# A change to a kernel

A Trainium2 kernel in Tile. Each change is traced through the code before it is run; then its result is given, and at the end why.

## The inputs

The reference program's inputs, by name, type and shape:

~~~text
x: float32 [3125, 256]
src: int32 [53125]
dst: int32 [53125]
edge_weight: float32 [53125]
L0_gnn_W0: float32 [128, 256]
L0_gnn_b0: float32 [128]
L0_gnn_W1: float32 [128, 128]
L0_gnn_b1: float32 [128]
L0_mix_wq: float32 [256, 256]
L0_mix_wk: float32 [256, 256]
L0_mix_wv: float32 [256, 256]
L0_mix_wo: float32 [256, 256]
L0_mix_bo: float32 [256]
L0_mix_ln_k_g: float32 [64]
L0_mix_ln_k_b: float32 [64]
L0_mix_ln_v_g: float32 [64]
L0_mix_ln_v_b: float32 [64]
L0_ffn_gate_w: float32 [256, 8]
L0_ffn_gate_b: float32 [8]
L0_ffn_w1: float32 [8, 256, 1024]
L0_ffn_b1: float32 [8, 1024]
L0_ffn_w2: float32 [8, 1024, 256]
L0_ffn_b2: float32 [8, 256]
~~~

## The kernel

This version passes the check below. Parts that the changes do not touch are left out, as marked.

~~~python
from contextlib import ExitStack
import concourse.bass as bass
import concourse.tile as tile
from concourse import mybir
from concourse.masks import make_identity
from concourse._compat import with_exitstack
FP = mybir.dt.float32
BF = mybir.dt.bfloat16
I32 = mybir.dt.int32
AF = mybir.ActivationFunctionType
ALU = mybir.AluOpType
AX = mybir.AxisListType
PSUM = bass.MemoryType.PSUM
P = 128
N = 3125
D = 256
HD = 128
NE = 53125
NT = 25
NP = NT * P
LAST = N - (NT - 1) * P
SW = 512
STRIPS = [(0, 4), (4, 4), (8, 4), (12, 4), (16, 4), (20, 3), (23, 2)]
EL = 125
EK = NE // EL
EW = 5
NWIN = EK // EW
DUMP = NP * NP
GR = 5
NG = N // GR
GC = 125
NC = NG // GC
SLOT = 128
CA = NP // P
GP = GR * CA
GB = 16
NEXP = 8
CAP = 489
CT = [(j * P, min(P, CAP - j * P)) for j in range((CAP + P - 1) // P)]
F = 1024
FC = F // P
XROWS = NEXP * CAP
FAR = 1 << 20
XW = 2 * D + 2
EPS = 1e-5
FMAX = 3.4028234663852886e38
def rows_all(ap, offset, n):
    return bass.AP(tensor=ap.tensor, offset=ap.offset + offset, ap=[[0, P], [1, n]])
@with_exitstack
def gps_layer(ctx: ExitStack, tc: tile.TileContext, a: dict, out: bass.AP):
    nc = tc.nc
    adj = nc.dram_tensor("adj", [NP * NP + EW * P, 1], FP, kind="Internal").ap()
    keys = nc.dram_tensor("keys", [NE], FP, kind="Internal").ap()
    xbuf = nc.dram_tensor("xbuf", [XROWS, XW], FP, kind="Internal").ap()
    adj_rows = adj[0 : NP * NP].rearrange("(c r) one -> c (r one)", r=NP)
    const = ctx.enter_context(tc.tile_pool(name="const", bufs=1))
    keep = ctx.enter_context(tc.tile_pool(name="keep", bufs=1))
    small = ctx.enter_context(tc.tile_pool(name="small", bufs=3))
    ps_acc = ctx.enter_context(tc.tile_pool(name="ps_acc", bufs=4, space=PSUM))
    ps_mm = ctx.enter_context(tc.tile_pool(name="ps_mm", bufs=2, space=PSUM))
    def acc():
        return ps_acc.tile([P, SW], FP, tag="acc", name="acc")
    mm_pools = [ps_mm]
    def mm():
        mm_pools.append(mm_pools.pop(0))
        return mm_pools[-1].tile([P, SW], FP, tag="mm", name="mm")
    ident = const.tile([P, P], FP)
    make_identity(nc, ident)
    eps_t = const.tile([P, 1], FP)
    nc.vector.memset(eps_t, EPS)
    xa = keep.tile([P, NT, D], FP, tag="xa", name="xa")
    xn = keep.tile([P, NT, D], FP, tag="xn", name="xn")
    def load_tiles(dst, src, t0, t1):
        full = min(t1, NT - 1)
        if full > t0:
            nc.scalar.dma_start(
                dst[:, t0:full, :], src[t0 * P : full * P, :].rearrange("(t p) d -> p t d", p=P)
            )
        if t1 == NT:
            nc.scalar.dma_start(dst[:LAST, NT - 1, :], src[(NT - 1) * P : N, :])
    def inv_sqrt(dst, var, nt):
        v = small.tile([P, 4], FP, tag="nv", name="nv")[:, :nt]
        h = small.tile([P, 4], I32, tag="nh", name="nh")[:, :nt]
        t = small.tile([P, 4], FP, tag="nt", name="nt")[:, :nt]
        nc.vector.tensor_scalar(v, var, EPS, None, op0=ALU.add)
        nc.vector.tensor_scalar(h, v.bitcast(I32), 1, None, op0=ALU.arith_shift_right)
        nc.vector.tensor_scalar(
            dst.bitcast(I32), h, -1.0, float(0x5F3759DF), op0=ALU.mult, op1=ALU.add
        )
        for _ in range(3):
            nc.vector.scalar_tensor_tensor(t, dst, -0.5, dst, op0=ALU.mult, op1=ALU.mult)
            nc.vector.tensor_tensor(t, t, v, ALU.mult)
            nc.vector.scalar_tensor_tensor(dst, t, 1.5, dst, op0=ALU.add, op1=ALU.mult)
    def layer_norm(dst, src, nt):
        mv = small.tile([P, 4, 2], FP, tag="mv", name="mv")
        for j in range(nt):
            st = small.tile([P, 6], FP, tag="st", name="st")
            nc.vector.bn_stats(st, src[:, j, :])
            nc.vector.bn_aggr(mv[:, j, :], st)
        rs = small.tile([P, 4], FP, tag="rs", name="rs")
        nc.scalar.activation(rs[:, :nt], mv[:, :nt, 1], AF.Sqrt, bias=eps_t, scale=1.0)
        nc.vector.reciprocal(rs[:, :nt], rs[:, :nt])
        for j in range(nt):
# ... lines 104 to 106 left out
            )
    def transposed(dst, src, nt):
        for d in range(2):
            pt = mm()
            for j in range(nt):
                nc.tensor.transpose(
                    pt[:, j * P : (j + 1) * P], src[:, j, d * P : (d + 1) * P], ident
                )
            nc.scalar.copy(dst[:, d, : nt * P], pt[:, : nt * P])
    def softmax(dst, src, nt, w):
        mx = small.tile([P, 4], FP, tag="mx", name="mx")
# ... lines 118 to 122 left out
        sm = small.tile([P, 4], FP, tag="sm", name="sm")
# ... lines 124 to 128 left out
    def general():
        with ExitStack() as ph:
            build = ph.enter_context(tc.tile_pool(name="g_build", bufs=1))
            wide = ph.enter_context(tc.tile_pool(name="g_wide", bufs=4))
            junk = ph.enter_context(tc.tile_pool(name="g_junk", bufs=2))
            win = ph.enter_context(tc.tile_pool(name="g_win", bufs=4))
            zero = build.tile([P, NP], FP)
            nc.vector.memset(zero, 0.0)
            def key_of(dst, t_src, t_dst):
                ri = build.tile([EL, EK], I32, tag="ri", name="ri")
                ci = build.tile([EL, EK], I32, tag="ci", name="ci")
                nc.sync.dma_start(ri, t_src)
                nc.sync.dma_start(ci, t_dst)
                rf = build.tile([EL, EK], FP, tag="rf", name="rf")
                cf = build.tile([EL, EK], FP, tag="cf", name="cf")
                nc.vector.tensor_copy(rf, ri)
                nc.vector.tensor_copy(cf, ci)
                nc.vector.scalar_tensor_tensor(
                    dst, cf, float(NP), rf, op0=ALU.mult, op1=ALU.add
                )
            key_f = build.tile([EL, EK], FP)
            key_of(key_f, a["src"], a["dst"])
            nc.sync.dma_start(keys.rearrange("(p k) -> p k", k=EK), key_f)
            key_c = build.tile([EL, EK], FP)
            key_of(key_c, a["src_c"], a["dst_c"])
            di = build.tile([EL, EK], I32)
# ... lines 155 to 158 left out
            to_dump = build.tile([EL, EK], FP)
            nc.vector.tensor_copy(to_dump, di)
            nc.vector.tensor_sub(to_dump, to_dump, key_c)
            ei = build.tile([EL, EW * EL], I32)
            nc.gpsimd.iota(ei, pattern=[[1, EW * EL]], base=0, channel_multiplier=-1)
            later = build.tile([EL, EW * EL], BF)
            nc.vector.tensor_scalar(later, ei, 0.0, None, op0=ALU.is_gt)
            sums = build.tile([EL, EK], FP)
            idx = build.tile([EL, EK], I32)
# ... lines 168 to 172 left out
            def window(w):
                kb = wide.tile([P, EW * EL], FP, tag="kb", name="kb")
                vb = wide.tile([P, EW * EL], FP, tag="vb", name="vb")
                nc.sync.dma_start(kb, rows_all(keys, w * EW * EL, EW * EL))
                nc.sync.dma_start(vb, rows_all(a["edge_weight"], w * EW * EL, EW * EL))
                seen = win.tile([EL, EW], FP, tag="seen", name="seen")
                for j in range(EW):
# ... lines 180 to 182 left out
                    jk = junk.tile([EL, EW * EL], FP, tag="jk", name="jk")
# ... lines 184 to 188 left out
                    jb = junk.tile([EL, EW * EL], BF, tag="jb", name="jb")
# ... lines 190 to 214 left out
    g_pool = att_scope.enter_context(tc.tile_pool(name="g_pool", bufs=1, side="right"))
    att = att_scope.enter_context(tc.tile_pool(name="att", bufs=1, side="right"))
    g = g_pool.tile([P, NT, HD], FP)
    xnT = att.tile([P, 2, NP], FP)
    w_kv = att.tile([P, 2, 2 * D], FP)
    w_q = att.tile([P, 2, D], FP)
    w_o = att.tile([P, 2, D], FP)
    ln_g = att.tile([P, 8, 64], FP)
    ln_b = att.tile([P, 8, 64], FP)
    b_o = att.tile([P, D], FP)
    kvT = att.tile([P, 2, P], FP)
    kvo = att.tile([P, 2, D], FP)
    w_mix = att.tile([P, 2, D], FP)
    with ExitStack() as ph:
        build = ph.enter_context(tc.tile_pool(name="build", bufs=1))
        early = ExitStack()
        find = early.enter_context(tc.tile_pool(name="find", bufs=1))
        prep = early.enter_context(tc.tile_pool(name="prep", bufs=NC))
        tab_i = find.tile([EL, EK + 1], I32)
        tab = find.tile([EL, EK + 2], FP)
# ... lines 235 to 240 left out
        fi = find.tile([P, 1], I32)
        nc.gpsimd.iota(fi, pattern=[[0, 1]], base=0, channel_multiplier=EK)
        ti = find.tile([P, NG], I32)
        nc.gpsimd.iota(ti, pattern=[[GR, NG]], base=0, channel_multiplier=0)
        gi = find.tile([P, NC], I32)
        nc.gpsimd.iota(gi, pattern=[[GR * GC, NC]], base=0, channel_multiplier=GR)
        si = find.tile([P, P], I32)
        nc.gpsimd.iota(si, pattern=[[1, P]], base=0, channel_multiplier=0)
        thr = find.tile([P, NG], FP)
        nc.vector.tensor_copy(thr, ti)
        g_thr = build.tile([P, NC], FP)
        nc.vector.tensor_copy(g_thr, gi)
        steps_f = build.tile([P, P], FP)
        nc.vector.tensor_copy(steps_f, si)
        ones_f = find.tile([P, EK], FP)
# ... lines 256 to 259 left out
        part = find.tile([EL, NG], FP)
# ... lines 261 to 264 left out
        start = find.tile([GC, NC], FP)
        lt = find.tile([GC, EK], FP)
        first = find.tile([GC, NC], FP)
# ... lines 268 to 277 left out
        some = find.tile([GC, NC], FP)
# ... lines 279 to 284 left out
        start_i = find.tile([GC, NC], I32)
# ... lines 286 to 289 left out
        weights = a["edge_weight"].rearrange("(e one) -> e one", one=1)
        edge = build.tile([P, 4, NG], FP)
        matched = find.tile([GC, NC], FP)
        runs = []
        for c in range(NC):
            q = prep.tile([GC, 4, SLOT], FP, tag="q", name="q")
            ends = prep.tile([GC, 2, SLOT], I32, tag="ends", name="ends")
# ... lines 297 to 311 left out
        for c, (q, ends) in enumerate(runs):
            cut = prep.tile([GC, 2, SLOT], I32, tag="cut", name="cut")
# ... lines 314 to 324 left out
            hit = prep.tile([GC, SLOT], FP, tag="hit", name="hit")
# ... lines 326 to 339 left out
        total = mm()
        nc.tensor.matmul(total[:1, :NC], ones_f[:GC, 0:1], matched, start=True, stop=True)
        found = find.tile([1, 1], FP)
        nc.vector.tensor_reduce(found, total[:1, :NC], AX.X, ALU.add)
        found_i = keep.tile([1, 1], I32, tag="found", name="found")
        nc.vector.tensor_copy(found_i, found)
        early.close()
        ps_b = ph.enter_context(tc.tile_pool(name="ps_b", bufs=2, space=PSUM))
        sel = ph.enter_context(tc.tile_pool(name="sel", bufs=3))
        stage = ph.enter_context(tc.tile_pool(name="stage", bufs=2))
        def batch(g0):
            ng = min(GB, NG - g0)
            row, blk, cell, val = (edge[:, i, g0 : g0 + ng, None] for i in range(4))
            in_row = sel.tile([P, GB, GR], FP, tag="in_row", name="in_row")[:, :ng]
# ... lines 354 to 358 left out
            in_blk = sel.tile([P, GB, CA], FP, tag="in_blk", name="in_blk")[:, :ng]
# ... lines 360 to 363 left out
            lhs = sel.tile([P, GB, GR, CA], FP, tag="lhs", name="lhs")[:, :ng]
            nc.vector.tensor_tensor(
                lhs, in_row[:, :, :, None].to_broadcast([P, ng, GR, CA]),
                in_blk[:, :, None, :].to_broadcast([P, ng, GR, CA]), ALU.mult,
            )
            rhs = sel.tile([P, GB, P], FP, tag="rhs", name="rhs")[:, :ng]
# ... lines 370 to 373 left out
            st = stage.tile([P, GB, P], FP, tag="st", name="st_rows")
            for j0 in range(0, ng, 4):
                nj = min(4, ng - j0)
                k = g0 // 4 + j0 // 4
                p = ps_b.tile([P, SW], FP, tag="b", name="b") if k % 3 == 2 else acc()
                for j in range(nj):
                    nc.tensor.matmul(
                        p[:GP, j * P : (j + 1) * P], lhs[:, j0 + j], rhs[:, j0 + j],
                        start=True, stop=True,
                    )
                nc.scalar.copy(
                    st[:GP, j0 : j0 + nj, :],
                    p[:GP, : nj * P].rearrange("p (g b) -> p g b", b=P),
                )
            rows = adj[g0 * GP * P : (g0 + ng) * GP * P, :].rearrange(
                "(g p b) one -> p g (b one)", p=GP, b=P
            )
            nc.sync.dma_start(rows[:112], st[:112, :ng, :])
            nc.sync.dma_start(rows[112:GP], st[112:GP, :ng, :])
        nc.scalar.dma_start(w_kv, a["wkv"].rearrange("(c p) n -> p c n", p=P))
        nc.scalar.dma_start(w_q, a["wq"].rearrange("(c p) n -> p c n", p=P))
        nc.scalar.dma_start(w_o, a["woT"].rearrange("(c p) n -> p c n", p=P))
        nc.scalar.dma_start(b_o, rows_all(a["bo"], 0, D))
        for i, (gain, bias) in enumerate((("ln_k_g", "ln_k_b"), ("ln_v_g", "ln_v_b"))):
            for dst, name in ((ln_g, gain), (ln_b, bias)):
                v = a[name]
                nc.scalar.dma_start(
                    dst[:, 4 * i : 4 * i + 4, :],
                    bass.AP(tensor=v.tensor, offset=v.offset, ap=[[0, P], [0, 4], [1, 64]]),
                )
        nc.vector.memset(kvT, 0.0)
        for w in range(0, NG, GB):
            batch(w)
    found_v = nc.values_load(found_i[0:1, 0:1], min_val=0, max_val=NE)
    with tc.If(found_v < NE):
        general()
    w0T = const.tile([P, 2, HD], FP)
    nc.sync.dma_start(w0T, a["w0T"].rearrange("(c p) n -> p c n", p=P))
    w1T = const.tile([P, HD], FP)
    nc.sync.dma_start(w1T, a["w1T"])
    b0 = const.tile([P, 1], FP)
    nc.sync.dma_start(b0, a["b0"].rearrange("(p one) -> p one", one=1))
    b1 = const.tile([P, HD], FP)
    nc.sync.dma_start(b1, rows_all(a["b1"], 0, HD))
    gate_w = const.tile([P, 2, NEXP], FP)
    nc.sync.dma_start(gate_w, a["gate_w"].rearrange("(c p) n -> p c n", p=P))
    gate_b = const.tile([P, NEXP], FP)
    nc.sync.dma_start(gate_b, rows_all(a["gate_b"], 0, NEXP))
    f_b1 = const.tile([P, NEXP, FC], FP)
    nc.sync.dma_start(f_b1, a["f_b1"].rearrange("p (e f) -> p e f", f=FC))
    ones = const.tile([P, P], FP)
    nc.vector.memset(ones, 1.0)
    gate_c = const.tile([P, 2, NEXP], FP)
    pm = mm()
    for d in range(2):
        nc.tensor.matmul(pm[:, :NEXP], ones, gate_w[:, d, :], start=(d == 0), stop=(d == 1))
    nc.vector.scalar_tensor_tensor(
        gate_c, pm[:, None, :NEXP].to_broadcast([P, 2, NEXP]), -1.0 / D, gate_w,
        op0=ALU.mult, op1=ALU.add,
    )
    ri = const.tile([P, P], I32)
    nc.gpsimd.iota(ri, pattern=[[1, P]], base=0, channel_multiplier=-1)
    upto = const.tile([P, P], FP)
    nc.vector.tensor_scalar(upto, ri, 0.0, None, op0=ALU.is_ge)
    pi = const.tile([P, NEXP], I32)
    nc.gpsimd.iota(pi, pattern=[[-1, NEXP]], base=NEXP, channel_multiplier=0)
    rev = const.tile([P, NEXP], FP)
    nc.vector.tensor_copy(rev, pi)
    qi = const.tile([1, NEXP], I32)
    nc.gpsimd.iota(qi, pattern=[[CAP, NEXP]], base=-1, channel_multiplier=0)
    run = const.tile([P, NEXP], FP)
    nc.vector.memset(run, 0.0)
    nc.vector.tensor_copy(run[:1, :], qi)
    tok = const.tile([P, NT], I32)
    nc.gpsimd.iota(tok, pattern=[[P, NT]], base=0, channel_multiplier=1)
    s_idx = const.tile([P, NT], I32)
    gnn = ctx.enter_context(ExitStack())
    hold = gnn.enter_context(tc.tile_pool(name="hold", bufs=1))
    apool = gnn.enter_context(tc.tile_pool(name="apool", bufs=4))
    zpool = gnn.enter_context(tc.tile_pool(name="zpool", bufs=2))
    kvp = att_scope.enter_context(tc.tile_pool(name="kvp", bufs=2, side="right"))
    hT = hold.tile([P, 2, NP], FP)
    nc.vector.memset(hT[:, :, N:], 0.0)
    empty = hold.tile([P, XW], FP)
    nc.vector.memset(empty, 0.0)
    nc.vector.memset(empty[:, 2 * D + 1 : 2 * D + 2].bitcast(I32), NP)
    n = NEXP * CAP // P
    nc.gpsimd.dma_start(
        xbuf[: n * P, :].rearrange("(p t) d -> p t d", p=P),
        empty[:, None, :].to_broadcast([P, n, XW]),
    )
    nc.gpsimd.dma_start(xbuf[n * P :, :], empty[: NEXP * CAP - n * P, :])
    CH = 5
    def spmm(s, stationary, n, between=lambda i: None):
        t0, nt = STRIPS[s]
        c0, w = t0 * P, min(nt * P, N - t0 * P)
        ps = [acc() for _ in range(n)]
        for q in range(NT // CH):
            at = apool.tile([P, CH, SW], FP, tag="at", name="at")
            r0, full = q * CH * P, min(CH, (N - q * CH * P) // P)
            nc.sync.dma_start(
                at[:, :full, :w],
                adj_rows[r0 : r0 + full * P, c0 : c0 + w].rearrange("(c p) r -> p c r", p=P),
            )
            if full < CH:
                nc.sync.dma_start(at[:LAST, full, :w], adj_rows[r0 + full * P : N, c0 : c0 + w])
            for i in range(CH):
                c = q * CH + i
                k = P if c < NT - 1 else LAST
                for d in range(n):
                    nc.tensor.matmul(
                        ps[d][:, :w], stationary(c, d)[:k], at[:k, i, :w],
                        start=(c == 0), stop=(c == NT - 1),
                    )
            between(s * (NT // CH) + q)
        return ps
    ps_kv = att_scope.enter_context(tc.tile_pool(name="ps_kv", bufs=1, space=PSUM))
    pk = [ps_kv.tile([P, P], FP, tag=f"kv{hp}", name=f"pk{hp}") for hp in range(2)]
    def kv_tile(t):
        pkv = mm()
        for d in range(2):
            nc.tensor.matmul(
                pkv, xnT[:, d, t * P : (t + 1) * P], w_kv[:, d, :],
                start=(d == 0), stop=(d == 1),
            )
        p3 = pkv.rearrange("p (h d) -> p h d", d=64)
        mean = small.tile([P, 8], FP, tag="kmean", name="kmean")
        nc.vector.tensor_reduce(mean, p3, AX.X, ALU.add)
        nc.vector.tensor_scalar_mul(mean, mean, 1.0 / 64.0)
        kv = kvp.tile([P, 8, 64], FP, tag="kv", name="kv")
# ... lines 504 to 506 left out
        sq = kvp.tile([P, 8, 64], FP, tag="sq", name="sq")
        nc.scalar.activation(sq, kv, AF.Square, scale=0.125)
        rs = small.tile([P, 8], FP, tag="krs", name="krs")
        nc.vector.tensor_reduce(rs, sq, AX.X, ALU.add)
        nc.scalar.activation(rs, rs, AF.Sqrt, bias=eps_t, scale=1.0)
# ... lines 512 to 516 left out
        for hp in range(2):
# ... lines 518 to 520 left out
            )
    def mix_weights():
        for hp in range(2):
            for s in range(2):
# ... lines 525 to 530 left out
        for i in range(2):
# ... lines 532 to 537 left out
            nc.vector.tensor_copy(w_mix[:, i, :], p[:, :D])
    def mix_tiles(t0, nt):
        p = mm()
        for j in range(nt):
# ... lines 542 to 556 left out
    steps += [lambda t=t: mix_tiles(t, min(2, NT - t)) for t in range(0, NT, 2)]
    def beside(i):
        if i < len(steps) and steps[i]:
            steps[i]()
    for s, (t0, nt) in enumerate(STRIPS):
        c0, w = t0 * P, min(nt * P, N - t0 * P)
        ps = spmm(s, lambda c, d: xn[:, c, d * P : (d + 1) * P], 2, beside)
        nc.vector.tensor_copy(hT[:, 0, c0 : c0 + w], ps[0][:, :w])
        nc.scalar.copy(hT[:, 1, c0 : c0 + w], ps[1][:, :w])
        pg = mm()
        for j in range(nt):
            for d in range(2):
                nc.tensor.matmul(
                    pg[:, j * HD : (j + 1) * HD],
                    hT[:, d, c0 + j * P : c0 + (j + 1) * P], w0T[:, d, :],
                    start=(d == 0), stop=(d == 1),
                )
        nc.vector.tensor_copy(
            g[:, t0 : t0 + nt, :], pg[:, : nt * HD].rearrange("p (t d) -> p t d", d=HD)
        )
    late = keep.tile([P, NT, D], FP, tag="xn", name="late")
    s0, h_hi = late[:, :, :HD], late[:, :, HD:]
    def padded(p, t0, nt, func, **how):
        w = min(nt * P, N - t0 * P)
        zT = zpool.tile([P, SW], FP, tag="zT", name="zT")
        if w < nt * P:
            nc.vector.memset(zT[:, w : nt * P], 0.0)
        nc.scalar.activation(zT[:, :w], p[:, :w], func, **how)
        return zT
    for s, (t0, nt) in enumerate(STRIPS):
        (p,) = spmm(s, lambda c, d: g[:, c, :], 1, lambda i: beside(i + len(STRIPS) * NT // CH))
        zT = padded(p, t0, nt, AF.Identity, bias=b0, scale=1.0)
        pz = mm()
        for j in range(nt):
            nc.tensor.transpose(
                pz[:, j * P : (j + 1) * P], zT[:, j * P : (j + 1) * P], ident
            )
        softmax(
            s0[:, t0 : t0 + nt, :], pz[:, : nt * P].rearrange("p (t d) -> p t d", d=HD), nt, HD
        )
        lo = zpool.tile([P, 4, HD], FP, tag="lo", name="lo")
        for j in range(0, nt, 2):
            m = min(2, nt - j)
            t = t0 + j
            pt = mm()
            for i in range(m):
                for d in range(2):
                    nc.tensor.transpose(
                        pt[:, i * D + d * P : i * D + (d + 1) * P],
                        hT[:, d, (t + i) * P : (t + i + 1) * P], ident,
                    )
            h3 = pt[:, : m * D].rearrange("p (t d) -> p t d", d=D)
            nc.scalar.copy(h_hi[:, t : t + m, :], h3[:, :, HD:])
            nc.vector.tensor_tensor(
                lo[:, j : j + m, :], h3[:, :, :HD], s0[:, t : t + m, :], ALU.add
            )
        nc.scalar.activation(lo[:, :nt, :], lo[:, :nt, :], AF.Tanh)
        x = xa[:, t0 : t0 + nt, :HD]
        nc.vector.tensor_tensor(x, x, lo[:, :nt, :], ALU.add)
    att_scope.close()
    mm_pools.append(ctx.enter_context(tc.tile_pool(name="ps_m2", bufs=2, space=PSUM)))
    wts = ctx.enter_context(tc.tile_pool(name="wts", bufs=2, side="right"))
    def expert_weights(e):
        w1 = wts.tile([P, 2, F], FP, tag="w1", name="w1")
        nc.scalar.dma_start(w1, a["f_w1"][e].rearrange("(c p) f -> p c f", p=P))
        w2 = wts.tile([P, FC, D], FP, tag="w2", name="w2")
        nc.scalar.dma_start(w2, a["f_w2"][e].rearrange("(c p) d -> p c d", p=P))
        b2 = wts.tile([P, D], FP, tag="b2", name="b2")
        nc.scalar.dma_start(b2, rows_all(a["f_b2"], e * D, D))
        return w1, w2, b2
    ahead = [expert_weights(e) for e in range(2)]
    strip = gnn.enter_context(tc.tile_pool(name="strip", bufs=2))
    rpool = gnn.enter_context(tc.tile_pool(name="rpool", bufs=3))
    for s, (t0, nt) in enumerate(STRIPS):
        tiles = slice(t0, t0 + nt)
        def st(tag):
            return small.tile([P, 4, NEXP], FP, tag=tag, name=tag)[:, :nt, :]
        def st1(tag):
            return small.tile([P, 4], FP, tag=tag, name=tag)[:, :nt]
        def wide_(v):
            return v[:, :, None].to_broadcast([P, nt, NEXP])
        rows = rpool.tile([P, 4, XW], FP, tag="rows", name="rows")[:, :nt, :]
        x = rows[:, :, D : 2 * D]
        nc.scalar.copy(x[:, :, :HD], xa[:, tiles, :HD])
        nc.gpsimd.tensor_copy(rows[:, :, 2 * D + 1].bitcast(I32), tok[:, tiles])
        stats = small.tile([P, 4, 2, 6], FP, tag="stats", name="stats")
        for j in range(nt):
            nc.vector.bn_stats(stats[:, j, 0, :], x[:, j, :HD])
        (p,) = spmm(s, lambda c, d: s0[:, c, :], 1)
        zT = padded(p, t0, nt, AF.Copy)
        pz = mm()
        for j in range(nt):
            nc.tensor.matmul(
                pz[:, j * HD : (j + 1) * HD], zT[:, j * P : (j + 1) * P], w1T,
                start=True, stop=True,
            )
        s1 = strip.tile([P, 4, HD], FP, tag="s1", name="s1")[:, :nt, :]
        nc.vector.tensor_tensor(
            s1, pz[:, : nt * HD].rearrange("p (t d) -> p t d", d=HD),
            b1[:, None, :].to_broadcast([P, nt, HD]), ALU.add,
        )
        mx = st1("mx1")
        nc.vector.tensor_reduce(mx, s1, AX.X, ALU.max, negate=True)
        sm = st1("sm1")
        for j in range(nt):
            nc.scalar.activation(
                s1[:, j, :], s1[:, j, :], AF.Exp, bias=mx[:, j : j + 1], scale=1.0,
                accum_out=sm[:, j : j + 1],
            )
        nc.vector.reciprocal(sm, sm)
        for j in range(nt):
            nc.vector.scalar_tensor_tensor(
                s1[:, j, :], s1[:, j, :], sm[:, j : j + 1], h_hi[:, t0 + j, :],
                op0=ALU.mult, op1=ALU.add,
            )
        nc.scalar.activation(s1, s1, AF.Tanh)
        nc.vector.tensor_tensor(x[:, :, HD:], xa[:, tiles, HD:], s1, ALU.add)
        xT = strip.tile([P, 2, SW], FP, tag="xT", name="xT")
        transposed(xT, x, nt)
        pg = mm()
        for j in range(nt):
            for d in range(2):
                nc.tensor.matmul(
                    pg[:, j * NEXP : (j + 1) * NEXP], xT[:, d, j * P : (j + 1) * P],
                    gate_c[:, d, :], start=(d == 0), stop=(d == 1),
                )
        mv = small.tile([P, 4, 2], FP, tag="mv", name="mv")[:, :nt, :]
        for j in range(nt):
            nc.vector.bn_stats(stats[:, j, 1, :], x[:, j, HD:])
            nc.vector.bn_aggr(mv[:, j, :], stats[:, j, :, :])
        rs = st1("rs2")
        inv_sqrt(rs, mv[:, :, 1], nt)
        logit = st("logit")
        nc.vector.tensor_tensor(
            logit, pg[:, : nt * NEXP].rearrange("p (t e) -> p t e", e=NEXP), wide_(rs), ALU.mult
        )
        nc.vector.tensor_tensor(
            logit, logit, gate_b[:, None, :].to_broadcast([P, nt, NEXP]), ALU.add
        )
        top = st1("top")
        nc.vector.tensor_reduce(top, logit, AX.X, ALU.max)
        oh = st("oh")
        nc.vector.tensor_tensor(oh, logit, wide_(top), ALU.is_ge)
        nc.vector.tensor_tensor(oh, oh, rev[:, None, :].to_broadcast([P, nt, NEXP]), ALU.mult)
        first = st1("first")
        nc.vector.tensor_reduce(first, oh, AX.X, ALU.max)
        nc.vector.tensor_tensor(oh, oh, wide_(first), ALU.is_equal)
        pp = mm()[:, : nt * NEXP]
        p3 = pp.rearrange("p (t e) -> p t e", e=NEXP)
        nc.tensor.matmul(
            pp, ones, run[:, None, :].to_broadcast([P, nt, NEXP]), start=True, stop=False
        )
        for j in range(nt - 1):
            nc.tensor.matmul(
                p3[:, j + 1 :, :], ones,
                oh[:, j : j + 1, :].to_broadcast([P, nt - 1 - j, NEXP]), start=False, stop=False,
            )
        nc.tensor.matmul(pp, upto, oh, start=False, stop=True)
        nmr = st1("nmr")
        nc.vector.scalar_tensor_tensor(
            nmr, mv[:, :, 0], -1.0, rs, op0=ALU.mult, op1=ALU.mult
        )
        for j in range(nt):
            nc.scalar.activation(
                rows[:, j, :D], x[:, j, :], AF.Identity, bias=nmr[:, j : j + 1],
                scale=rs[:, j : j + 1],
            )
        nc.vector.tensor_tensor(logit, logit, wide_(top), ALU.subtract)
        nc.scalar.activation(logit, logit, AF.Exp)
        end = st1("end")
        nc.vector.tensor_scalar(
            end, first, -float(CAP), float((NEXP + 1) * CAP), op0=ALU.mult, op1=ALU.add
        )
        took = st("took")
        nc.vector.tensor_tensor(took, oh, p3, ALU.mult)
        row = st1("row")
        nc.vector.tensor_reduce(row, took, AX.X, ALU.add)
        nc.vector.tensor_tensor(end, row, end, ALU.is_ge)
        nc.vector.scalar_tensor_tensor(
            s_idx[:, tiles], end, float(FAR), row, op0=ALU.mult, op1=ALU.add
        )
        sm = st1("sm2")
        nc.vector.tensor_reduce(sm, logit, AX.X, ALU.add)
        nc.vector.reciprocal(rows[:, :, 2 * D], sm)
        for j in range(nt):
            nc.vector.tensor_tensor(run, run, oh[:, j, :], ALU.add)
        for j in range(nt):
            t = t0 + j
            n = P if t < NT - 1 else LAST
            sc = nc.gpsimd.indirect_dma_start(
                out=xbuf,
                out_offset=bass.IndirectOffsetOnAxis(ap=s_idx[:n, t : t + 1], axis=0),
                in_=rows[:n, j, :],
                in_offset=None,
                bounds_check=XROWS - 1,
                oob_is_err=False,
            )
            tc.declare_no_dep(sc.ins, group="slots", reason="tokens have rows of their own")
            tc.add_to_no_dep_group("slots", sc.ins)
        full = min(nt, NT - 1 - t0)
        nc.sync.dma_start(
            out[t0 * P : (t0 + full) * P, :].rearrange("(t p) d -> p t d", p=P), x[:, :full, :]
        )
        if full < nt:
            nc.sync.dma_start(out[(t0 + full) * P : N, :], x[:LAST, full, :])
    gnn.close()
    with ExitStack() as ph:
        ffn = ph.enter_context(tc.tile_pool(name="ffn", bufs=2))
        fin = ph.enter_context(tc.tile_pool(name="fin", bufs=3))
        fc1 = ph.enter_context(tc.tile_pool(name="fc1", bufs=1))
        lim = fc1.tile([P, 3], FP)
        nc.vector.memset(lim[:, 0:1], 1e4)
        nc.vector.memset(lim[:, 1:2], -1e4)
        nc.vector.memset(lim[:, 2:3], 0.0)
        for e in range(NEXP):
            w1, w2, b2 = ahead[e] if e < 2 else expert_weights(e)
            r0, r1 = e * CAP, (e + 1) * CAP
            rw = r0 + CT[-1][0]
            xe = ffn.tile([P, 4, XW], FP, tag="xe", name="xe")
            nc.sync.dma_start(xe[:, :3, :], xbuf[r0:rw, :].rearrange("(t p) d -> p t d", p=P))
            nc.sync.dma_start(xe[: CT[-1][1], 3, :], xbuf[rw:r1, :])
            xeT = ffn.tile([P, 2, CAP], FP, tag="xeT", name="xeT")
            for d in range(2):
                pt = mm()
                for j, (c0, n) in enumerate(CT):
                    nc.tensor.transpose(
                        pt[:, c0 : c0 + n], xe[:n, j, d * P : (d + 1) * P], ident[:n, :n]
                    )
                nc.scalar.copy(xeT[:, d, :], pt[:, :CAP])
            hm = ffn.tile([P, FC, CAP], FP, tag="hm", name="hm")
            for f in range(FC):
                p = acc()
                for d in range(2):
                    nc.tensor.matmul(
                        p[:, :CAP], w1[:, d, f * P : (f + 1) * P], xeT[:, d, :],
                        start=(d == 0), stop=(d == 1),
                    )
                nc.scalar.activation(
                    hm[:, f, :], p[:, :CAP], AF.Relu, bias=f_b1[:, e, f : f + 1], scale=1.0
                )
            for j, (c0, n) in enumerate(CT):
                p = mm()
                for f in range(FC):
                    nc.tensor.matmul(
                        p[:n, :D], hm[:, f, c0 : c0 + n], w2[:, f, :],
                        start=(f == 0), stop=(f == FC - 1),
                    )
                y = fin.tile([P, D], FP, tag="y", name="y")[:n]
                nc.vector.tensor_tensor(y, p[:n, :D], b2[:n], ALU.add)
                nc.scalar.activation(y, y, AF.Copy, scale=xe[:n, j, 2 * D : 2 * D + 1])
                for i in range(3):
                    mk = fin.tile([P, D], I32, tag="mk", name="mk")[:n]
                    if i == 0:
                        nc.vector.tensor_scalar(mk, y, FMAX, None, op0=ALU.is_gt)
                    elif i == 1:
                        nc.vector.tensor_scalar(mk, y, -FMAX, None, op0=ALU.is_lt)
                    else:
                        nc.vector.tensor_tensor(mk, y, y, ALU.not_equal)
                    nc.vector.copy_predicated(y, mk, lim[:n, i : i + 1].to_broadcast([n, D]))
                nc.vector.tensor_tensor(y, y, xe[:n, j, D : 2 * D], ALU.add)
                sc = nc.gpsimd.indirect_dma_start(
                    out=out,
                    out_offset=bass.IndirectOffsetOnAxis(
                        ap=xe[:n, j, 2 * D + 1 : 2 * D + 2].bitcast(I32), axis=0
                    ),
                    in_=y,
                    in_offset=None,
                    bounds_check=N - 1,
                    oob_is_err=False,
                )
                tc.declare_no_dep(sc.ins, group="out", reason="tokens have rows of their own")
                tc.add_to_no_dep_group("out", sc.ins)
def kernel(**inputs):
    import numpy as np
    import concourse.bacc as bacc
    from concourse.bass_utils import run_bass_kernel_spmd
    v = {k: np.asarray(x) for k, x in inputs.items()}
    by_column = lambda x: x.reshape(EK, EL).T
    laid = {
        "x": v["x"],
        "src": v["src"].reshape(EL, EK),
        "dst": v["dst"].reshape(EL, EK),
        "src_c": by_column(v["src"]),
        "dst_c": by_column(v["dst"]),
        "edge_weight": v["edge_weight"],
        "w0T": v["L0_gnn_W0"].T,
        "b0": v["L0_gnn_b0"],
        "w1T": v["L0_gnn_W1"].T,
        "b1": v["L0_gnn_b1"],
        "wq": v["L0_mix_wq"],
        "wkv": np.concatenate([v["L0_mix_wk"].T, v["L0_mix_wv"].T], axis=1),
        "woT": v["L0_mix_wo"].T,
        "bo": v["L0_mix_bo"],
        "ln_k_g": v["L0_mix_ln_k_g"],
        "ln_k_b": v["L0_mix_ln_k_b"],
        "ln_v_g": v["L0_mix_ln_v_g"],
        "ln_v_b": v["L0_mix_ln_v_b"],
        "gate_w": v["L0_ffn_gate_w"],
        "gate_b": v["L0_ffn_gate_b"],
        "f_w1": v["L0_ffn_w1"],
        "f_b1": v["L0_ffn_b1"].reshape(NEXP, FC, P).transpose(2, 0, 1).reshape(P, NEXP * FC),
        "f_w2": v["L0_ffn_w2"],
        "f_b2": v["L0_ffn_b2"].reshape(NEXP * D),
    }
    nc = bacc.Bacc("TRN2", target_bir_lowering=False, num_devices=1)
    arrays, args = {}, {}
    for name, x in laid.items():
        x = np.ascontiguousarray(x)
        arrays[f"in_{name}"] = x
        args[name] = nc.dram_tensor(
            f"in_{name}", x.shape, mybir.dt.from_np(x.dtype), kind="ExternalInput"
        ).ap()
    out = nc.dram_tensor("out_0", (N, D), FP, kind="ExternalOutput").ap()
    with tile.TileContext(nc) as tc:
        gps_layer(tc, args, out)
    r = run_bass_kernel_spmd(nc, [arrays], core_ids=[0])
    return r.results[0]["out_0"]
~~~

## The check

Each version is built for the chip and then run in the instruction-level simulator with its race detector on. The run must end, and the outputs must be finite and agree with the reference within bounds. A version can fail by a data race, a semaphore race, a deadlock, NaN or inf, wrong values, a read of memory that it has not written, or a refusal by the build. The simulator fills memory that was never written with NaN and refuses most reads of bytes that still belong to an earlier tile. Tile gives a tile its slot at its first write; tiles of one tag take their slots in the order in which the code first writes them, while other ready work may be reordered; a deadlock over slots is found when the kernel is built.

## Change 1, to the kernel above

~~~diff
--- before.py
+++ after.py
@@ -36,7 +36,8 @@
 GB = 16
 NEXP = 8
 CAP = 489
-CT = [(j * P, min(P, CAP - j * P)) for j in range((CAP + P - 1) // P)]
+HALF = 2 * P
+BIG = 4
 F = 1024
 FC = F // P
 XROWS = NEXP * CAP
@@ -419,8 +420,6 @@
     nc.sync.dma_start(gate_w, a["gate_w"].rearrange("(c p) n -> p c n", p=P))
     gate_b = const.tile([P, NEXP], FP)
     nc.sync.dma_start(gate_b, rows_all(a["gate_b"], 0, NEXP))
-    f_b1 = const.tile([P, NEXP, FC], FP)
-    nc.sync.dma_start(f_b1, a["f_b1"].rearrange("p (e f) -> p e f", f=FC))
     ones = const.tile([P, P], FP)
     nc.vector.memset(ones, 1.0)
     gate_c = const.tile([P, 2, NEXP], FP)
@@ -447,6 +446,12 @@
     tok = const.tile([P, NT], I32)
     nc.gpsimd.iota(tok, pattern=[[P, NT]], base=0, channel_multiplier=1)
     s_idx = const.tile([P, NT], I32)
+    ki = const.tile([1, NEXP], I32)
+    nc.gpsimd.iota(
+        ki, pattern=[[-8 * CAP - 1, NEXP]], base=8 + NEXP - 1, channel_multiplier=0
+    )
+    key_base = const.tile([1, NEXP], FP)
+    nc.vector.tensor_copy(key_base, ki)
     gnn = ctx.enter_context(ExitStack())
     hold = gnn.enter_context(tc.tile_pool(name="hold", bufs=1))
     apool = gnn.enter_context(tc.tile_pool(name="apool", bufs=4))
@@ -616,14 +621,21 @@
     att_scope.close()
     mm_pools.append(ctx.enter_context(tc.tile_pool(name="ps_m2", bufs=2, space=PSUM)))
     wts = ctx.enter_context(tc.tile_pool(name="wts", bufs=2, side="right"))
+    f_w1 = a["f_w1"].rearrange("e (c p) f -> p e c f", p=P)
+    f_w2 = a["f_w2"].rearrange("e (c p) d -> p e c d", p=P)
+    f_b2 = a["f_b2"].rearrange("(e d) -> e d", d=D)
+    f_b1 = a["f_b1"].rearrange("p (e f) -> p e f", f=FC)
     def expert_weights(e):
+        one = bass.ds(e, 1)
         w1 = wts.tile([P, 2, F], FP, tag="w1", name="w1")
-        nc.scalar.dma_start(w1, a["f_w1"][e].rearrange("(c p) f -> p c f", p=P))
+        nc.scalar.dma_start(w1[:, None], f_w1[:, one])
         w2 = wts.tile([P, FC, D], FP, tag="w2", name="w2")
-        nc.scalar.dma_start(w2, a["f_w2"][e].rearrange("(c p) d -> p c d", p=P))
-        b2 = wts.tile([P, D], FP, tag="b2", name="b2")
-        nc.scalar.dma_start(b2, rows_all(a["f_b2"], e * D, D))
-        return w1, w2, b2
+        nc.scalar.dma_start(w2[:, None], f_w2[:, one])
+        b1_e = wts.tile([P, FC], FP, tag="b1_e", name="b1_e")
+        nc.scalar.dma_start(b1_e[:, None], f_b1[:, one])
+        b2_e = wts.tile([P, D], FP, tag="b2_e", name="b2_e")
+        nc.scalar.dma_start(b2_e[:, None], f_b2[one, :].partition_broadcast(P))
+        return w1, w2, b1_e, b2_e
     ahead = [expert_weights(e) for e in range(2)]
     strip = gnn.enter_context(tc.tile_pool(name="strip", bufs=2))
     rpool = gnn.enter_context(tc.tile_pool(name="rpool", bufs=3))
@@ -635,34 +647,34 @@
             return small.tile([P, 4], FP, tag=tag, name=tag)[:, :nt]
         def wide_(v):
             return v[:, :, None].to_broadcast([P, nt, NEXP])
+        stats = small.tile([P, 4, 2, 6], FP, tag="stats", name="stats")
+        for j in range(nt):
+            nc.vector.bn_stats(stats[:, j, 0, :], xa[:, t0 + j, :HD])
+        (p,) = spmm(s, lambda c, d: s0[:, c, :], 1)
+        zT = padded(p, t0, nt, AF.Copy)
+        pz = mm()
+        for j in range(nt):
+            nc.tensor.matmul(
+                pz[:, j * HD : (j + 1) * HD], zT[:, j * P : (j + 1) * P], w1T,
+                start=True, stop=True,
+            )
+        s1 = strip.tile([P, 4, HD], FP, tag="s1", name="s1")[:, :nt, :]
+        nc.vector.tensor_tensor(
+            s1, pz[:, : nt * HD].rearrange("p (t d) -> p t d", d=HD),
+            b1[:, None, :].to_broadcast([P, nt, HD]), ALU.add,
+        )
+        mx = st1("mx1")
+        nc.vector.tensor_reduce(mx, s1, AX.X, ALU.max, negate=True)
+        sm = st1("sm1")
+        for j in range(nt):
+            nc.scalar.activation(
+                s1[:, j, :], s1[:, j, :], AF.Exp, bias=mx[:, j : j + 1], scale=1.0,
+                accum_out=sm[:, j : j + 1],
+            )
         rows = rpool.tile([P, 4, XW], FP, tag="rows", name="rows")[:, :nt, :]
         x = rows[:, :, D : 2 * D]
         nc.scalar.copy(x[:, :, :HD], xa[:, tiles, :HD])
         nc.gpsimd.tensor_copy(rows[:, :, 2 * D + 1].bitcast(I32), tok[:, tiles])
-        stats = small.tile([P, 4, 2, 6], FP, tag="stats", name="stats")
-        for j in range(nt):
-            nc.vector.bn_stats(stats[:, j, 0, :], x[:, j, :HD])
-        (p,) = spmm(s, lambda c, d: s0[:, c, :], 1)
-        zT = padded(p, t0, nt, AF.Copy)
-        pz = mm()
-        for j in range(nt):
-            nc.tensor.matmul(
-                pz[:, j * HD : (j + 1) * HD], zT[:, j * P : (j + 1) * P], w1T,
-                start=True, stop=True,
-            )
-        s1 = strip.tile([P, 4, HD], FP, tag="s1", name="s1")[:, :nt, :]
-        nc.vector.tensor_tensor(
-            s1, pz[:, : nt * HD].rearrange("p (t d) -> p t d", d=HD),
-            b1[:, None, :].to_broadcast([P, nt, HD]), ALU.add,
-        )
-        mx = st1("mx1")
-        nc.vector.tensor_reduce(mx, s1, AX.X, ALU.max, negate=True)
-        sm = st1("sm1")
-        for j in range(nt):
-            nc.scalar.activation(
-                s1[:, j, :], s1[:, j, :], AF.Exp, bias=mx[:, j : j + 1], scale=1.0,
-                accum_out=sm[:, j : j + 1],
-            )
         nc.vector.reciprocal(sm, sm)
         for j in range(nt):
             nc.vector.scalar_tensor_tensor(
@@ -761,48 +773,78 @@
             nc.sync.dma_start(out[(t0 + full) * P : N, :], x[:LAST, full, :])
     gnn.close()
     with ExitStack() as ph:
-        ffn = ph.enter_context(tc.tile_pool(name="ffn", bufs=2))
+        ffn = ph.enter_context(tc.tile_pool(name="ffn", bufs=3))
         fin = ph.enter_context(tc.tile_pool(name="fin", bufs=3))
         fc1 = ph.enter_context(tc.tile_pool(name="fc1", bufs=1))
         lim = fc1.tile([P, 3], FP)
         nc.vector.memset(lim[:, 0:1], 1e4)
         nc.vector.memset(lim[:, 1:2], -1e4)
         nc.vector.memset(lim[:, 2:3], 0.0)
-        for e in range(NEXP):
-            w1, w2, b2 = ahead[e] if e < 2 else expert_weights(e)
-            r0, r1 = e * CAP, (e + 1) * CAP
-            rw = r0 + CT[-1][0]
-            xe = ffn.tile([P, 4, XW], FP, tag="xe", name="xe")
-            nc.sync.dma_start(xe[:, :3, :], xbuf[r0:rw, :].rearrange("(t p) d -> p t d", p=P))
-            nc.sync.dma_start(xe[: CT[-1][1], 3, :], xbuf[rw:r1, :])
-            xeT = ffn.tile([P, 2, CAP], FP, tag="xeT", name="xeT")
+        total = mm()
+        nc.tensor.matmul(total[:, :NEXP], ones, run, start=True, stop=True)
+        order = fc1.tile([1, NEXP], FP)
+        nc.vector.scalar_tensor_tensor(
+            order, total[:1, :NEXP], 8.0, key_base, op0=ALU.mult, op1=ALU.add
+        )
+        nc.vector.max(order, order)
+        key_i = fc1.tile([1, NEXP], I32)
+        nc.vector.tensor_copy(key_i, order)
+        id_i = fc1.tile([1, NEXP], I32)
+        nc.vector.tensor_scalar(id_i, key_i, NEXP - 1, None, op0=ALU.bitwise_and)
+        nc.vector.tensor_scalar(id_i, id_i, -1.0, float(NEXP - 1), op0=ALU.mult, op1=ALU.add)
+        few = fc1.tile([1, 1], I32)
+        nc.vector.tensor_scalar(
+            few, key_i[:, BIG : BIG + 1], float(8 * HALF + 8), None, op0=ALU.is_lt
+        )
+        def tokens(row, slots):
+            xe = ffn.tile([P, 2, XW], FP, tag="xe", name="xe")
+            n = slots // P
+            nc.sync.dma_start(
+                xe[:, :n, :], xbuf[bass.ds(row, n * P), :].rearrange("(t p) d -> p t d", p=P)
+            )
+            if n * P < slots:
+                nc.sync.dma_start(
+                    xe[: slots - n * P, n, :], xbuf[bass.ds(row + n * P, slots - n * P), :]
+                )
+            return xe
+        def turned(xe, slots):
+            tiles = [(c, min(P, slots - c)) for c in range(0, slots, P)]
+            xeT = ffn.tile([P, 2, HALF], FP, tag="xeT", name="xeT")
+            pt = mm()
             for d in range(2):
-                pt = mm()
-                for j, (c0, n) in enumerate(CT):
+                for j, (c, n) in enumerate(tiles):
                     nc.tensor.transpose(
-                        pt[:, c0 : c0 + n], xe[:n, j, d * P : (d + 1) * P], ident[:n, :n]
+                        pt[:, d * HALF + c : d * HALF + c + n],
+                        xe[:n, j, d * P : (d + 1) * P], ident[:n, :n],
                     )
-                nc.scalar.copy(xeT[:, d, :], pt[:, :CAP])
-            hm = ffn.tile([P, FC, CAP], FP, tag="hm", name="hm")
+            nc.scalar.copy(
+                xeT[:, :, :slots], pt.rearrange("p (d s) -> p d s", d=2)[:, :, :slots]
+            )
+            return xeT
+        def inner(xeT, w1, b1_e, slots):
+            hm = ffn.tile([P, FC, HALF], FP, tag="hm", name="hm")
             for f in range(FC):
                 p = acc()
                 for d in range(2):
                     nc.tensor.matmul(
-                        p[:, :CAP], w1[:, d, f * P : (f + 1) * P], xeT[:, d, :],
+                        p[:, :slots], w1[:, d, f * P : (f + 1) * P], xeT[:, d, :slots],
                         start=(d == 0), stop=(d == 1),
                     )
                 nc.scalar.activation(
-                    hm[:, f, :], p[:, :CAP], AF.Relu, bias=f_b1[:, e, f : f + 1], scale=1.0
-                )
-            for j, (c0, n) in enumerate(CT):
+                    hm[:, f, :slots], p[:, :slots], AF.Relu, bias=b1_e[:, f : f + 1], scale=1.0
+                )
+            return hm
+        def outer(hm, xe, w2, b2_e, slots):
+            for j, c in enumerate(range(0, slots, P)):
+                n = min(P, slots - c)
                 p = mm()
                 for f in range(FC):
                     nc.tensor.matmul(
-                        p[:n, :D], hm[:, f, c0 : c0 + n], w2[:, f, :],
+                        p[:n, :D], hm[:, f, c : c + n], w2[:, f, :],
                         start=(f == 0), stop=(f == FC - 1),
                     )
                 y = fin.tile([P, D], FP, tag="y", name="y")[:n]
-                nc.vector.tensor_tensor(y, p[:n, :D], b2[:n], ALU.add)
+                nc.vector.tensor_tensor(y, p[:n, :D], b2_e[:n], ALU.add)
                 nc.scalar.activation(y, y, AF.Copy, scale=xe[:n, j, 2 * D : 2 * D + 1])
                 for i in range(3):
                     mk = fin.tile([P, D], I32, tag="mk", name="mk")[:n]
@@ -826,6 +868,43 @@
                 )
                 tc.declare_no_dep(sc.ins, group="out", reason="tokens have rows of their own")
                 tc.add_to_no_dep_group("out", sc.ins)
+        def work(halves):
+            held = []
+            for weights, xe, slots in halves:
+                w1, w2, b1_e, b2_e = weights
+                xeT = turned(xe, slots)
+                if held:
+                    outer(*held)
+                held = [inner(xeT, w1, b1_e, slots), xe, w2, b2_e, slots]
+            outer(*held)
+        gate = tokens(0, HALF)
+        row_i = fc1.tile([1, NEXP], I32)
+        behind = fc1.tile([1, NEXP], FP)
+        nc.vector.tensor_scalar(
+            behind, gate[:1, 0, :NEXP], 0.0, 0.0, op0=ALU.is_lt, op1=ALU.mult
+        )
+        nc.vector.scalar_tensor_tensor(
+            behind, id_i, float(CAP), behind, op0=ALU.mult, op1=ALU.add
+        )
+        nc.vector.tensor_scalar(row_i, behind, float(HALF), None, op0=ALU.add)
+        def second(r):
+            e = nc.scalar.value_load(id_i[0:1, r : r + 1], min_val=0, max_val=NEXP - 1)
+            row = nc.sync.value_load(
+                row_i[0:1, r : r + 1], min_val=HALF, max_val=HALF + (NEXP - 1) * CAP
+            )
+            return expert_weights(e), tokens(row, CAP - HALF), CAP - HALF
+        few_v = nc.values_load(few[0:1, 0:1], min_val=0, max_val=1)
+        with tc.If(few_v < 1):
+            work(second(r) for r in range(BIG, NEXP))
+        def halves():
+            for e in range(NEXP):
+                yield (
+                    ahead[e] if e < len(ahead) else expert_weights(e),
+                    gate if e == 0 else tokens(e * CAP, HALF), HALF,
+                )
+            for r in range(BIG):
+                yield second(r)
+        work(halves())
 def kernel(**inputs):
     import numpy as np
     import concourse.bacc as bacc
~~~

### Trace

1. The diff, hunk by hunk.
 - Constants: `CT` goes; `HALF = 256` and `BIG = 4` arrive.
 - The resident `f_b1` const tile goes.
 - `ki` and `key_base` are added, [1, 8].
 - `expert_weights` takes `bass.ds(e, 1)` slices and four tiles (w1, w2, b1_e, b2_e) from `wts`, still `bufs=2`. `ahead` still makes two sets.
 - In the strip loop, `rows` moves below the exponentials, and `stats` reads `xa` directly.
 - FFN: `ffn` goes to 3 buffers. `total`, `order`, `key_i`, `id_i` and `few` are new, along with the helpers `tokens`, `turned`, `inner` and `outer`.
 - Tail: `work`, `gate`, `row_i`, `second`, an `If(few_v < 1)` around four second halves, then `work(halves())` with eight first halves and four second halves.

2. Is the sort key right? `run` starts on partition 0 as 489e − 1 and gains `oh` for each tile, so the column sum from `ones` × `run` is 489e − 1 + count. Times 8 this is 3912e − 8 + 8·count. `key_base` is 15 − 3913e. The sum is 8·count + 7 − e. For e = 0 the low three bits are 7 and 7 − 7 = 0; for e = 7 they are 0 and the id is 7. The largest intermediate is about 52,000, below the 2^24 limit the Trainium skill gives for exact integers on the vector engine. The key is exact.

3. Does `few` mean what is needed? Count 256 gives at most 2055, which is below 8·256 + 8 = 2056; count 257 gives at least 2056. `key_i[:, 4:5]` is the fifth largest. Padding rows of tile 24 may add up to 75 to counts, since `oh` covers all 128 partitions. That only inflates: a fifth inflated count of at most 256 still bounds the true counts behind it. The selection is conservative and correct.

4. Operands of the new vector lines: `total[:1, :NEXP]` is the only PSUM input, and `key_base` is in SBUF. `nc.vector.max(order, order)` reads and writes eight values in place. The `bitwise_and` works on I32 with an integer immediate, the form of the existing `arith_shift_right` with 1. GpSimd's iota writes SBUF. None of these lines shows an illegal memory.

5. Row ranges. `row_i` = 489·id + 256, so between 256 and 3679, which equals `HALF + (NEXP - 1) * CAP`. `tokens(row, 233)`: n = 1, so 128 rows, then 105 rows at row + 128. For id 7 the end is 3679 + 233 = 3912 = XROWS. In `tokens(e*489, 256)`, n = 2 and the remainder branch is skipped. Row registers are loaded on `nc.sync`, which issues those DMAs; `e` is loaded on `nc.scalar`, which issues the weight DMAs. Bounds and engines agree.

6. `turned`: one `mm` bank of 512 columns holds d = 0 at 0..255 and d = 1 at 256..511. The copy takes `[:, :, :slots]`, and 233 columns of each half were written for the second halves. Each transpose is its own write, so nothing accumulates across them. `inner` writes `hm[:, f, :slots]`; `outer` reads up to c + n = 233. No unwritten columns are read.

7. Moved strip code: `stats` reads `xa[:, t0 + j, :HD]`, the same values the copy put in `x`. `sm`, `mx` and `s1` are defined before `reciprocal(sm, sm)`. `x` is defined before `x[:, :, HD:]` is written. Names are intact.

8. Is there room? Old `ffn` per buffer: 4·514·4 = 8224, 3912 and 15648 bytes; two buffers make 55,568. New: 4112 + 2048 + 8192 = 14,352, times three is 43,056. `wts` gains 32 bytes per buffer, while the const pool loses 256. The total shrinks.

9. Slots in the steady loop `work(halves())`, taken alone. e = 0 and e = 1 use `ahead`. Before e = 2 is yielded, the trip for e = 1 has issued `outer` of 0 and `inner` of 1, so set 0 is fully read and `expert_weights(2)` takes its slot. At e = 3, set 1's `outer` was issued in the trip of e = 2. At the last trip, r = 3, the held set is r = 2 and r = 1 is finished. Two weight slots suffice in this loop.

10. Slots in the `If`, which the code places before that loop. What occupies `wts` on entry? `ahead = [expert_weights(e) for e in range(2)]` ran before the strips, and its DMAs are the first writes of two w1 tiles and two w2 tiles. With `bufs=2`, both slots of tags `w1`, `w2`, `b1_e` and `b2_e` are taken. Their only readers are `inner` and `outer` inside `work(halves())`, issued after the `If`.

11. Trip r = 4 inside the `If`: `second(4)` calls `expert_weights(e)`, whose `nc.scalar.dma_start(w1[:, None], ...)` is the first write of a third `w1` tile. It needs the slot of `ahead[0]`, which is released only after `inner` for expert 0. That reader stands behind the `If`, whose body is scheduled as one unit with nothing outside interleaved.

12. Could the scheduler hoist expert 0's `inner` ahead of the `If` to free the slot? That `inner` first writes an `hm` tile. Tiles of tag `hm` are first written in code order, and r = 4's `hm` comes first. The r = 4 `hm` needs `p[:, :slots]` from a matmul on r = 4's `w1`, which is the tile waiting for the slot. So w1(r4) waits for inner(0), which waits behind hm(r4), which waits for w1(r4). The cycle closes even with maximal hoisting. `acc` tiles give the same order.

13. Does the runtime value of `few` rescue it? The body is traced and slots are assigned whatever `few_v` is, so the build meets the cycle even with data that would skip the branch. `general()` did not have this problem visibly: it opens its own pools inside its branch.

14. Remaining place: `gate` takes one of three `xe` slots across the `If`. The branch has two more live at once (current and held). `row_i` depends on `gate` through `behind`, and the zero product is added harmlessly even if the comparison saw odd data.

15. Weighing: the arithmetic, bounds, space and steady loop hold up. The `If` asks for a third weight set while two preloaded sets await readers placed after it. This is met at build time, before any data is run, on every schedule. The forecast is a slot deadlock on the `wts` tags.

Verdict before the run: it deadlocks (chance of passing: 4 in 100).

### Result

The version deadlocked.

~~~text
DeadlockException: Deadlock detected!
Tile w1_8478 (needed by I-8459, BassTileConditionalBlock from kernel.py::897) is waiting for a slot of tag 'w1' (without tag= or offset=, a tile's tag is its name) of pool 'wts' (bufs=2); all of that tag's slots are held by w1_7256, w1_7264.
If the tiles on a line above must be live at the same time, raise bufs= for their tag or give some of them another tag.
  line 949, in kernel: with tile.TileContext(nc) as tc:
~~~

## Trying a fix

Steps 10 to 12 found it: `w1_8478` is the third `w1` tile, wanted by the conditional block I-8459, while `w1_7256` and `w1_7264`, the two `ahead` sets, fill `bufs=2` of `wts`. The repair must put their readers in front of the branch; two more sets are 34,880 bytes.

~~~diff
--- before.py
+++ after.py
@@ -894,7 +894,4 @@
             )
             return expert_weights(e), tokens(row, CAP - HALF), CAP - HALF
-        few_v = nc.values_load(few[0:1, 0:1], min_val=0, max_val=1)
-        with tc.If(few_v < 1):
-            work(second(r) for r in range(BIG, NEXP))
         def halves():
             for e in range(NEXP):
@@ -906,4 +903,7 @@
                 yield second(r)
         work(halves())
+        few_v = nc.values_load(few[0:1, 0:1], min_val=0, max_val=1)
+        with tc.If(few_v < 1):
+            work(second(r) for r in range(BIG, NEXP))
 def kernel(**inputs):
     import numpy as np
~~~

Every reader of both `ahead` sets and of `gate` now stands before the branch, and `work` ends with `outer(*held)`, so no tile waits on a later reader. Inside the branch at most two weight sets and two `xe` tiles are live, against 2 and 3 slots. No pool grows. Remaining risks are slot rotation of outer pools inside a conditional block, and a fault in the register-indexed loads that the deadlock hid. Chance of passing: 82 in 100.

The patched version passed the check.

The run confirms that with the branch after `work(halves())` the build and the simulator pass; the patched version was not run on a chip. It cures the fault with both preloaded sets kept, and gives up only the branch's place before the first halves. "The repair must put their readers in front of the branch" is too strong: preloading fewer sets, or preloading them into a pool of their own, could also free slots.

## Why change 1 failed

The deciding rule comes from the message and the code: a conditional block waits as one instruction for the slots its body needs, and the holders' readers are placed behind it and cannot be scheduled ahead of it, here because of the order of the `hm` tiles (step 12). In the earlier kernel the same `ahead` line was safe because the loop issued expert 0's readers before the third `expert_weights` call, the one for e = 2, with no block in between.

On a chip. The build stops while the instructions are being ordered, so no program exists and nothing reaches a chip.

The trace in hindsight. Steps 10 to 12 decided it, and the failing run bears them out.

Step 8, "the const pool loses 256", is false as a net: `f_b1` gives back 8·8·4 = 256 bytes, but `ki` and `key_base` add 32 each, so the pool loses 192. The total still shrinks, and space played no part.

The failing run agrees with step 13 that the fault is met at build time, before `few_v` has a value. Whether three `xe` slots are enough with `gate` held across the branch (step 14) is tested by neither run: the first stops at tag `w1`, and in the patched version `gate` has been read before the branch. The pass does bear out step 9: two weight slots suffice for the loop with two preloaded sets, and again for the branch that now follows it.

To carry over. When a conditional block is placed between a preload and its readers, count for each tag the slots still held by readers after the block, and check that enough remain for the tiles first written inside it.
